# Transformer block: causal attention, two layer norms, shared and routed gated experts

A Trainium2 kernel in raw Bass, and a series of changes to it. Each change is traced through the code, then its result is given.

The kernel takes eight images of 1024 tokens through an embedding, a layer norm, causal attention with eight heads, a second norm, a gated shared layer and routed experts. One list, `PERIOD`, interleaves the rest of image `i` with the front of image `i + 1`. Every engine walks that list: `FIRST` opens image 0, `image` runs once with 0 and then in a `Fori` (on `sp` once more with `B - 2`), and `LAST` closes image 7. `pe` writes scores, products and transposes to the PSUM tensors `b4` to `b7` and `pair`, `dve`, `act` and `pool` work on them or on SBUF copies, and `sp` moves query and key rows into `q_stack` and `k_stack`. Named semaphores order all of this, with wait values that grow linearly in `i`.

## The inputs

The reference program's inputs, by name, type and shape:

~~~text
x: float32 [8, 32, 32, 29]
L0_tok_W: float32 [29, 128]
L0_attn_Wq: float32 [128, 128]
L0_attn_bq: float32 [128]
L0_attn_Wk: float32 [128, 128]
L0_attn_bk: float32 [128]
L0_attn_Wv: float32 [128, 128]
L0_attn_bv: float32 [128]
L0_attn_Wo: float32 [128, 128]
L0_attn_bo: float32 [128]
L0_ffn_ln_scale: float32 [128]
L0_ffn_ln_bias: float32 [128]
L0_ffn_shared_in_w: float32 [512, 128]
L0_ffn_shared_out_w: float32 [128, 256]
L0_ffn_shared_out_b: float32 [128]
L0_ffn_expert_in_w: float32 [512, 128]
L0_ffn_expert_out_weight: float32 [8, 128, 256]
L0_ffn_expert_out_bias: float32 [8, 128]
L0_ffn_group_gate_w: float32 [2, 128]
L0_ffn_expert_gate_w: float32 [8, 128]
L0_ffn_group_bias: float32 [2]
L0_ffn_expert_bias: float32 [8]
~~~

## The kernel

This version passes the check below. Parts that the changes do not touch are left out, as marked.

~~~python
from contextlib import ExitStack
import numpy as np
import concourse.bass as bass
from concourse import mybir
F32 = mybir.dt.float32
F32R = mybir.dt.float32r
ALU = mybir.AluOpType
ACT = mybir.ActivationFunctionType
AX = mybir.AxisListType
P = 128
B, S, F = 8, 1024, 29
TILES = S // P
HALF = 512
HT = HALF // P
HEADS, DH = 8, 16
G4 = 4
HID = 256
EXPERTS, GROUPS, EG = 8, 2, 4
NGATE = GROUPS + EXPERTS
GATE_W = 32
ODD = 64
STACK = ODD + 3 * DH
SHIFT = P - 2
EPS = 1e-5
MASK = -100000.0
VW = 32
UNITS = [(0, 0), (1, 0), (0, 1), (1, 1)]
SCORE_STEPS = [(u, HT * half + t, j) for u, (g, half) in enumerate(UNITS) for t in range(HT) for j in range(G4)]
PROB_STEPS = [(u, kt) for u, (g, half) in enumerate(UNITS) for kt in range(HT * (half + 1))]
NS, NP_, NU = len(SCORE_STEPS), len(PROB_STEPS), len(UNITS)
UNIT_S = NS // NU
DIAG = [k for k, (u, kt) in enumerate(PROB_STEPS) if kt >= HT * UNITS[u][1]]
UNIT_LAST = [max(k for k, (u, _) in enumerate(PROB_STEPS) if u == v) for v in range(NU)]
KEYS_USED = max(k for k, (_, kt) in enumerate(PROB_STEPS) if kt < HT)
PT_SLOTS = 2
def prob_columns(k):
    u, kt = PROB_STEPS[k]
    q0 = max(0, kt * P - UNITS[u][1] * HALF)
    return q0, min(q0, HALF - 256)
def later(i):
    return not (isinstance(i, int) and i == 0)
IN_STEPS = [(kind, c, half) for half in range(2) for kind in (1, 0) for c in range(HID // P)]
NIN = len(IN_STEPS)
FRONT_STEPS = [("emb", 0), ("turn1", 0), ("q", 0), ("k", 0), ("v", 0), ("emb", 1), ("turn1", 1), ("q", 1), ("k", 1),
               ("v", 1)]
NF = len(FRONT_STEPS)
LN_STEPS = 2
COMBINE = 3
ROUTE = 20
def of_next_image(st):
    return (st[0] in ("emb", "turn1", "q", "k", "v") or st[0] == "score" and st[1] < 2 * UNIT_S or
            st[0] == "turn" and st[1] < 2)
# ... lines 53 to 71 left out
WEAVE = (
# ... lines 73 to 76 left out
def period(weave, woven):
    left = {name: iter(stream) for name, stream in woven.items()}
    return [next(left[name]) for name in weave]
PERIOD = period(WEAVE, streams())
FIRST = sorted((st for st in PERIOD if of_next_image(st)),
               key=lambda st: (3 if st[0] == "turn" or st[0] == "score" and st[1] >= 6 else
                               2 if st in (("q", 1), ("k", 1), ("v", 1)) else 1 if st[0] == "score" else 0))
LAST_WEAVE = (
# ... lines 85 to 88 left out
LAST = period(LAST_WEAVE, {name: [st for st in stream if not of_next_image(st)] for name, stream in streams().items()})
def build(nc, x_t, tok_w, pos, wq, wk, wv, wo, bq, bk, bv, bo, ln_s, ln_b, w_in, w_shared, w_expert, w_bias,
          w_gate, b_gate, out):
    with ExitStack() as ctx:
        def sb(name, shape, dt=F32):
            return ctx.enter_context(nc.sbuf_tensor(name, shape, dt))
        def sem(name):
            return ctx.enter_context(nc.semaphore(name))
        bank = [ctx.enter_context(nc.psum_tensor(f"bank{n}", [P, HALF], F32)) for n in (4, 5, 6, 7)]
        pair = [ctx.enter_context(nc.psum_tensor(f"pair{n}", [P, 2 * HALF], F32)) for n in range(2)]
# ... lines 99 to 206 left out
        shared_ready, base_made = sem("shared_ready"), sem("base_made")
        ex_ready, sela_made, sel_made, weighted, ex_step = (
            sem(n) for n in ("ex_ready", "sela_made", "sel_made", "weighted", "ex_step"))
        out_done = [sem(f"out_done_{half}") for half in range(2)]
        zeroed, ident_made = sem("zeroed"), sem("ident_made")
        stacks_zeroed = sem("stacks_zeroed")
        went_on = sem("went_on")
        out_v = out.rearrange("b (t p) c -> b p t c", p=P)
        CONSTS = 6
        def halfs(half):
            return slice(half * HALF, (half + 1) * HALF)
        def tiles(half):
            return slice(half * HT, (half + 1) * HT)
        def front_step(i, what, half):
            return i * NF + FRONT_STEPS.index((what, half)) + 1
        def slot_summed(i, q):
            return (i * TILES + q // 4 * HT - 1 + q % 4) * COMBINE
        def words(ap):
            return ap.bitcast(F32)
        def alone(eng, semaphore, value):
            eng.wait_ge(semaphore, value)
            eng.sem_inc(went_on, 1)
        block = ctx.enter_context(nc.Block())
        @block.sync
        def _(sp):
            def load_x(i):
                sp.dma_start(x_sb[:], x_t[:, bass.ds(i * S, S)]).then_inc(x_in, 16)
            load_x(0)
            for dst, src in ((tokw_sb, tok_w), (pos_sb, pos)):
                sp.dma_start(dst[:], src).then_inc(w_in0, 16)
            for dst, src in ((wq_sb, wq), (wk_sb, wk), (bq_sb, bq), (bk_sb, bk),
                             (wv_sb, wv), (bv_sb, bv), (bo_sb, bo)):
                sp.dma_start(dst[:], src).then_inc(w_in1, 16)
            for dst, src in ((wo_sb, wo), (lns_sb, ln_s), (lnb_sb, ln_b), (win_sb, w_in), (wshared_sb, w_shared),
                             (wex_sb, w_expert), (wbias_sb, w_bias), (wgate_sb, w_gate), (bgate_sb, b_gate)):
                sp.dma_start(dst if dst is win_sb or dst is wex_sb else dst[:], src).then_inc(w_in2, 16)
            sp.wait_ge(const_made, CONSTS)
            sp.wait_ge(stacks_zeroed, 3)
            for n in range(HEADS // 2):
                sp.dma_start(words(k_stack[SHIFT:P, n, :]), words(minus1.rearrange("r c n -> r (c n)"))).then_inc(ones_in, 16)
            def stacks(i, half, w):
                if w == 0:
                    sp.wait_ge(qkh_made, i * 4 + 2 * half + 2)
                    sp.wait_ge(qkl_made, i * 4 + 2 * half + 2)
                for n, part in enumerate((qk_h, (qk_h, qk_l)[w], (qk_l, qk_h)[w])):
                    for odd in range(2):
                        to = slice(odd * ODD + n * DH, odd * ODD + (n + 1) * DH)
                        stack = k_stack[to, :, halfs(half)] if w else q_stack[to, half, odd::2, :]
                        rows = part[odd * (P // 2):(odd + 1) * (P // 2), w, halfs(half)]
                        sp.dma_start(words(stack), words(rows)).then_inc(stack_in[half], 16)
            def maxima(i, u):
                g, half = UNITS[u]
                sp.wait_ge(ml_made, i * NU + u + 1)
                for row, part in ((SHIFT, mrow_h), (SHIFT + 1, mrow_l)):
                    dst = q_stack[row:row + 1, half, g * G4:(g + 1) * G4, :]
                    sp.dma_start(words(dst), words(part[:, u, :])).then_inc(m_in[u], 16)
            def store(i, half):
                sp.wait_ge(ex_step, (i * TILES + (half + 1) * HT) * COMBINE)
                sp.dma_start(out_v[i, :, tiles(half), :], acc[:, tiles(half), :]).then_inc(out_done[half], 16)
            def stage(i, st, loads=True):
                if st[0] == "turn":
                    maxima(i, st[1])
                elif st == ("k", 0):
                    stacks(i, 0, 0)
                    if not later(i):
                        stacks(i, 0, 1)
                elif st == ("k", 1):
                    stacks(i, 1, 0)
                    stacks(i, 1, 1)
                    if loads:
                        load_x(i + 1)
                elif st == ("combine", 3):
                    store(i, 0)
                elif st == ("combine", 7):
                    store(i, 1)
            def keys(i):
                sp.wait_ge(exp_done, i * NP_ * G4 + (KEYS_USED + 1) * G4)
                stacks(i + 1, 0, 1)
            def image(i, loads):
                for n, st in enumerate(PERIOD):
                    stage(i + of_next_image(st), st, loads)
                    if n == max(PERIOD.index(("k", 0)), PERIOD.index(("prob", KEYS_USED, G4 - 1))):
                        keys(i)
            for st in FIRST:
                stage(0, st)
            image(0, True)
            with sp.Fori(1, B - 2) as i:
                image(i, True)
            image(B - 2, False)
            for st in LAST:
                stage(B - 1, st)
            for half in range(2):
                sp.wait_ge(out_done[half], B * 16)
        @block.tensor
        def _(pe):
            def split_mm(dst, wh, wl, xh, xl, first=True, last=True):
                nc.tensor.matmul(dst, wh, xh, start=first, stop=False)
                nc.tensor.matmul(dst, wl, xh, start=False, stop=False)
                return nc.tensor.matmul(dst, wh, xl, start=False, stop=last)
            def front(i, kind, half):
                if kind == "emb":
                    pe.wait_ge(x_in, (i + 1) * 16)
                    if later(i) and half == 0:
                        pe.wait_ge(ml_made, i * NU)
                    if later(i) and half == 1:
                        pe.wait_ge(ant_made, i * 2)
                    for t in range(HT):
                        mm = nc.tensor.matmul((b7, b6)[half][:, t * P:(t + 1) * P],
                                              x_sb[:, (half * HT + t) * P:(half * HT + t + 1) * P],
                                              tokw_sb[:], start=True, stop=True)
                    mm.then_inc(front_mm, 1)
                if kind == "turn1":
                    pe.wait_ge(z_made, i * TILES + (half + 1) * HT)
                    if later(i) and half == 1:
                        pe.wait_ge(z2h_made, i * 2)
                    for t in range(HT):
                        mm = nc.tensor.transpose((b7, b6)[half][:, t * P:(t + 1) * P], z[:, half * HT + t, :], ident[:])
                    mm.then_inc(front_mm, 1)
                if kind in ("q", "k"):
                    w = "qk".index(kind)
                    pe.wait_ge(ztl_made, i * 2 + half + 1)
                    pe.wait_ge(zth_made, i * 2 + half + 1)
                    if w == 0 and half and later(i):
                        pe.wait_ge(route_step, (i * 2 - 1) * ROUTE + 1)
                    elif w == 0 and half:
                        pe.wait_ge(v_made, i * 2 + 1)
                    if w and half == 0:
                        pe.wait_ge(qkh_made, i * 4 + 1)
                    split_mm((b6 if half and w else b7)[:], wqk_h[:, w, :], wqk_l[:, w, :], zt_h[:, halfs(half)],
                             zt_l[:, halfs(half)]).then_inc(front_mm, 1)
                if kind == "v":
                    if half:
                        pe.wait_ge(qkh_made, i * 4 + 3)
                    elif later(i):
                        pe.wait_ge(base_made, i * 2 - 1)
                    else:
                        pe.wait_ge(qkh_made, i * 4 + 2)
                    for t in range(HT):
                        mm = nc.tensor.matmul(b7[:, t * P:(t + 1) * P],
                                              zt[:, (half * HT + t) * P:(half * HT + t + 1) * P],
                                              wv_sb[:], start=True, stop=True)
                    mm.then_inc(front_mm, 1)
            def score(i, s):
                u, t, j = SCORE_STEPS[s]
                hd = UNITS[u][0] * G4 + j
                if s == 0:
                    pe.wait_ge(stack_in[0], i * 192 + 192)
                    if later(i):
                        pe.wait_ge(exp_done, i * NP_ * G4)
                if s == UNIT_S:
                    pe.wait_ge(ml_made, i * NU + 1)
                if s == 2 * UNIT_S:
                    pe.wait_ge(stack_in[1], i * 192 + 192)
                    if later(i):
                        pe.wait_ge(sel_made, i * TILES)
                if s >= 2:
                    pe.wait_ge(s_taken, i * NS + s - 1)
                n = (t + 1) * P
                dst = pair[s % 2] if t >= HT else (b4, b5)[s % 2]
                for a, b in ([(0, max(256, n))] if n <= HALF else [(0, HALF), (HALF, max(HALF + 256, n))]):
                    mm = nc.tensor.matmul(dst[:, a:b], q_stack[0:STACK, t // HT, hd, t % HT * P:(t % HT + 1) * P],
                                          k_stack[0:STACK, hd // 2, a:b], start=True, stop=True)
                mm.then_inc(s_ready, 1)
            def turn(i, u):
                if u == 2 and later(i):
# ... lines 372 to 459 left out
            def forward(i, st, more):
# ... lines 461 to 482 left out
                elif kind == "counts":
                    half = st[1]
                    pe.wait_ge(route_step, (i * 2 + half + 1) * ROUTE)
                    if half == 0 and more:
                        pe.wait_ge(qkh_made, (i + 1) * 4 + 2)
                    elif half == 0:
                        pe.wait_ge(ml_made, (i + 1) * NU)
# ... lines 490 to 494 left out
                elif kind == "shared":
# ... lines 496 to 498 left out
                    if half and more:
                        pe.wait_ge(qkh_made, (i + 1) * 4 + 4)
                    elif half:
                        pe.wait_ge(z2h_made, i * 2 + 2)
# ... lines 503 to 530 left out
            def stage(i, st, more=True):
                if st[0] == "score":
                    score(i, st[1])
                elif st[0] == "turn":
                    turn(i, st[1])
                elif st[0] == "prob":
                    prob(i, st[1], st[2])
                elif st[0] == "weigh":
                    weigh(i, st[1])
                elif of_next_image(st):
                    front(i, st[0], st[1])
                elif st[0] in ("in", "counts", "shared", "expert"):
                    forward(i, st, more)
                elif st[0] != "combine":
                    post(i, st, more)
            def image(i):
                for st in PERIOD:
                    stage(i + of_next_image(st), st)
# ... lines 549 to 554 left out
                stage(0, st)
            pe.wait_ge(ones_in, HEADS // 2 * 16)
            pe.wait_ge(w_in2, 9 * 16)
            pe.wait_ge(wsplit_h, 2)
            pe.wait_ge(wsplit_l, 2)
            image(0)
            with pe.Fori(1, B - 1) as i:
                image(i)
            for st in LAST:
                stage(B - 1, st, False)
        @block.vector
        def _(dve):
            def front(i, kind, half):
                if kind == "emb":
                    dve.wait_ge(front_mm, front_step(i, "emb", half))
                    nc.vector.tensor_tensor(h[:, tiles(half), :], (b7, b6)[half][:].rearrange("p (t c) -> p t c", c=P),
                                            pos_sb[:, tiles(half), :], ALU.add).then_inc(h_made, 1)
                    dve.wait_ge(h_made, i * 2 + half + 1)
                    for t in range(half * HT, (half + 1) * HT):
                        nc.vector.bn_stats(stats[:, t, :], h[:, t, :]).then_inc(stat1, 1)
                    alone(dve, stat1, i * TILES + (half + 1) * HT)
                    for t in range(half * HT, (half + 1) * HT):
                        nc.vector.bn_aggr(mv[:, t, :], stats[:, t, :]).then_inc(mv_made, 1)
                if kind == "turn1":
                    dve.wait_ge(rs_made, i * 2 + half + 1)
                    for t in range(half * HT, (half + 1) * HT):
                        nc.vector.tensor_scalar(z[:, t, :], h[:, t, :], mv[:, t, 0:1], rs1[:, t:t + 1],
                                                ALU.subtract, ALU.mult).then_inc(z_made, 1)
                if kind == "v":
                    dve.wait_ge(front_mm, front_step(i, "v", half))
                    bias = bv_sb[:].rearrange("p (h d) -> p h d", d=DH).unsqueeze(1)
                    nc.vector.tensor_tensor(v[:, tiles(half), :, 0:DH],
                                            b7[:].rearrange("p (t h d) -> p t h d", h=HEADS, d=DH),
                                            bias.to_broadcast([P, HT, HEADS, DH]), ALU.add).then_inc(v_made, 1)
            def maxima_split(i, u):
                dve.wait_ge(m_turned, i * NU + u + 1)
                src = (b4 if u < 2 else b7)[0:UNIT_S, 0:P]
                nc.vector.tensor_copy(mrow_h[:, u, :], src).then_inc(mh_made, 1)
                dve.wait_ge(mh_made, i * NU + u + 1)
                nc.vector.tensor_tensor(mrow_l[:, u, :], src, mrow_h[:, u, :].bitcast(F32),
                                        ALU.subtract).then_inc(ml_made, 1)
            def score(i, s):
                u, t, j = SCORE_STEPS[s]
                n = (t + 1) * P
                col = u * UNIT_S + j * HT + t % HT
                alone(dve, s_ready, i * NS + s + 1)
                src = (pair[s % 2] if t >= HT else (b4, b5)[s % 2])[:, 0:n]
                nc.vector.tensor_tensor_reduce(src, src, causal[:, S - n:S], 1.0, -3.0e38, ALU.add, ALU.max,
                                               mx[:, col:col + 1]).then_inc(s_taken, 1)
            def post(i, st):
                kind, half = st[0], st[1]
                if kind == "to":
                    for m in range(2):
                        n = 2 * half + m
                        dve.wait_ge(to_ready, i * HT + n + 1)
                        src = ((b6, b7)[m][:] if half else pair[0][:, m * HALF:(m + 1) * HALF]).rearrange(
                            "p (k w) -> p k w", w=VW)
                        rc = rec[:, 2 * n:2 * n + 2, :].rearrange("p t h -> p (t h)")
                        nc.vector.reciprocal(rc, src[:, :, DH]).then_inc(rec_made, 1)
                        dve.wait_ge(rec_made, i * HT + n + 1)
                        nc.vector.tensor_tensor(an[:, 2 * n:2 * n + 2, :].rearrange("p t (h d) -> p (t h) d", d=DH),
                                                src[:, :, 0:DH], rc.unsqueeze(2).to_broadcast([P, 2 * HEADS, DH]),
                                                ALU.mult).then_inc(an_made, 1)
                if kind == "oproj":
                    dve.wait_ge(hb_made, i * 2 + half + 1)
                    if later(i):
                        dve.wait_ge(out_done[half], i * 16)
                    src = b7[:] if half else pair[1][:, HALF:2 * HALF]
                    dve.wait_ge(o_ready, i * 2 + half + 1)
                    nc.vector.tensor_tensor(h2[:, tiles(half), :], src.rearrange("p (t c) -> p t c", c=P),
                                            h[:, tiles(half), :], ALU.add).then_inc(h2_made, 1)
                    dve.wait_ge(h2_made, i * 2 + half + 1)
                    for t in range(half * HT, (half + 1) * HT):
                        nc.vector.bn_stats(stats2[:, t, :], h2[:, t, :]).then_inc(stat2, 1)
                    alone(dve, stat2, i * TILES + (half + 1) * HT)
                    for t in range(half * HT, (half + 1) * HT):
                        nc.vector.bn_aggr(mv2[:, t, :], stats2[:, t, :]).then_inc(mv2_made, 1)
                if kind == "z2t":
                    dve.wait_ge(ln2_step, (i * 2 + half + 1) * LN_STEPS)
                    for t in range(half * HT, (half + 1) * HT):
                        nc.vector.tensor_scalar(z2[:, t, :], h2[:, t, :], mv2[:, t, 0:1], rs2[:, t:t + 1],
                                                ALU.subtract, ALU.mult).then_inc(z2_made, 1)
                if kind == "route":
                    route(i, half, st[2])
            def route(i, half, part):
                base = (i * 2 + half) * ROUTE
                T = tiles(half)
                def needs(n):
                    dve.wait_ge(route_step, base + n)
                def step(ins):
                    ins.then_inc(route_step, 1)
                def over_i(ap):
                    return ap.unsqueeze(2).to_broadcast([P, HT, EG, EG])
                def over_j(ap):
                    return ap.unsqueeze(3).to_broadcast([P, HT, EG, EG])
                def square(ap):
                    return ap[:, T, :].rearrange("p t (i j) -> p t i j", j=EG)
# ... lines 652 to 699 left out
            def forward(i, st):
                kind = st[0]
                if kind == "in":
                    q, second = st[1:]
                    ex, c, half = IN_STEPS[q]
                    if not second:
                        return
                    ab = pair[q % 2]
                    if later(i) or q:
                        dve.wait_ge(hid_made, i * NIN + q)
                    if q % 4 < 2 and (later(i) or half):
                        dve.wait_ge(ex_step, slot_summed(i, q))
                    dve.wait_ge(tanh_done, i * NIN + q + 1)
                    dve.wait_ge(in_ready, (i * NIN + q + 1) * 2)
                    nc.vector.scalar_tensor_tensor(from_dve[:, q % 2, :], from_act[:, q % 2, :], 1.0, ab[:, 0:HALF],
                                                   ALU.add, ALU.mult).then_inc(gate_made, 1)
                    dve.wait_ge(gate_made, i * NIN + q + 1)
                    if ex and (later(i) or half):
                        dve.wait_ge(hidl_made, i * 4 + 2 * half)
                    elif later(i) or half:
                        dve.wait_ge(shared_ready, i * 2 + half)
                    nc.vector.scalar_tensor_tensor(hid[:, ex, c, :], from_dve[:, q % 2, :], 0.5,
                                                   ab[:, HALF:2 * HALF], ALU.mult, ALU.mult).then_inc(hid_made, 1)
                elif kind == "shared":
                    half = st[1]
                    dve.wait_ge(shared_ready, i * 2 + half + 1)
                    nc.vector.tensor_tensor(acc[:, tiles(half), :], (b7, b6)[half][:].rearrange("p (t c) -> p t c", c=P),
                                            h2[:, tiles(half), :], ALU.add).then_inc(base_made, 1)
                elif kind == "expert":
                    t, second = st[1:]
                    slot = t % 2
                    if not second:
                        return
                    if t % HT == 0:
                        dve.wait_ge(hid_made, i * NIN + (t // HT + 1) * 4)
                        dve.wait_ge(route_step, (i * 2 + t // HT + 1) * ROUTE)
                    elif t % HT >= 2:
                        dve.wait_ge(ex_step, (i * TILES + t - 1) * COMBINE)
                    dve.wait_ge(sela_made, i * TILES + t + 1)
                    dve.wait_ge(ex_ready, (i * TILES + t + 1) * GROUPS)
                    nc.vector.scalar_tensor_tensor(from_dve[:, slot, :], pair[slot][:, HALF:2 * HALF], gm[:, t, 1:2],
                                                   from_act[:, slot, :], ALU.mult, ALU.add).then_inc(sel_made, 1)
            def stage(i, st):
                if st[0] == "score":
                    score(i, st[1])
                elif st[0] == "turn":
                    maxima_split(i, st[1])
                elif of_next_image(st):
                    front(i, st[0], st[1])
                elif st[0] == "combine":
                    pass
                elif st[0] in ("in", "counts", "shared", "expert"):
                    forward(i, st)
                else:
                    post(i, st)
            def image(i):
                for st in PERIOD:
                    stage(i + of_next_image(st), st)
            nc.vector.memset(words(k_stack[:, 0:2, :]), 0.0).then_inc(stacks_zeroed, 1)
            dve.wait_ge(w_in0, 2 * 16)
            stage(0, FIRST[0])
# ... lines 761 to 767 left out
            stage(0, FIRST[1])
            nc.vector.memset(words(k_stack[:, 2:, :]), 0.0).then_inc(stacks_zeroed, 1)
            dve.wait_ge(const_made, CONSTS)
            for st in FIRST[2:]:
                stage(0, st)
            dve.wait_ge(w_in2, 9 * 16)
            image(0)
            with dve.Fori(1, B - 1) as i:
                image(i)
            for st in LAST:
                stage(B - 1, st)
        @block.scalar
        def _(act):
            def front(i, kind, half):
                if kind == "turn1":
                    if later(i):
                        act.wait_ge(z2l_made, i * 2 - 1 + half)
                    act.wait_ge(front_mm, front_step(i, "turn1", half))
                    src = (b7, b6)[half]
                    nc.scalar.copy(zt[:, halfs(half)], src[:]).then_inc(zt_made, 1)
                    nc.scalar.copy(zt_h[:, halfs(half)], src[:]).then_inc(zth_made, 1)
                if kind in ("q", "k"):
                    w = "qk".index(kind)
                    src, bias = (b6 if half and w else b7), (bq_sb, bk_sb)[w]
                    act.wait_ge(front_mm, front_step(i, kind, half))
                    nc.scalar.activation(qk[:, w, halfs(half)], src[:], ACT.Identity,
                                         bias=bias[:, 0:1]).then_inc(qk_made, 1)
                    nc.scalar.activation(qk_h[:, w, halfs(half)], src[:], ACT.Identity,
                                         bias=bias[:, 0:1]).then_inc(qkh_made, 1)
            def take(i, u):
                g, half = UNITS[u]
                act.wait_ge(pv_done, i * NP_ + UNIT_LAST[u] + 1)
                nc.scalar.copy(ot[:, g, halfs(half)], b6[:]).then_inc(pv_taken, 1)
            def prob(i, k, j):
                u, kt = PROB_STEPS[k]
                q0, _ = prob_columns(k)
                if j == 0 and (k >= PT_SLOTS or later(i)):
                    act.wait_ge(pv_done, i * NP_ + max(0, k - PT_SLOTS + 1))
                p = k * G4 + j
                act.wait_ge(st_ready, i * NP_ * G4 + p + 1)
                nc.scalar.activation(pt[:, k % PT_SLOTS, j, q0:HALF], (b4, b5)[p % 2][:, q0:HALF], ACT.Exp,
                                     scale=0.25).then_inc(exp_done, 1)
            def post(i, st):
                kind, half = st[0], st[1]
                if kind == "ant":
                    act.wait_ge(ant_ready, i * 2 + half + 1)
                    nc.scalar.copy(ant[:, halfs(half)], b6[:] if half else pair[1][:, 0:HALF]).then_inc(ant_made, 1)
                if kind == "z2t":
                    src = b6[:] if half else pair[0][:, 0:HALF]
                    act.wait_ge(z2t_ready, i * 2 + half + 1)
                    for dst, made in ((z2t, z2t_made), (z2t_h, z2h_made)):
                        nc.scalar.activation(dst[:, halfs(half)], src, ACT.Identity, bias=lnb_sb[:, 0:1],
                                             scale=lns_sb[:, 0:1]).then_inc(made, 1)
                if kind == "route" and st[2] == 0:
                    act.wait_ge(route_step, (i * 2 + half) * ROUTE + 9)
                    nc.scalar.activation(eprob[:, tiles(half), :], esub[:, tiles(half), :], ACT.Exp).then_inc(eexp_done, 1)
            def forward(i, st):
                kind = st[0]
                if kind == "in":
                    q, second = st[1:]
                    half = IN_STEPS[q][2]
                    if not second:
                        if q % 4 < 2 and (later(i) or half):
                            act.wait_ge(ex_step, slot_summed(i, q))
                        act.wait_ge(in_ready, (i * NIN + q) * 2 + 1)
                        nc.scalar.activation(from_act[:, q % 2, :], pair[q % 2][:, 0:HALF], ACT.Tanh,
                                             scale=0.5).then_inc(tanh_done, 1)
                        return
                    if IN_STEPS[q - 1][0] == 1 and q % 4:
                        _, c, half = IN_STEPS[q - 1]
                        act.wait_ge(hid_made, i * NIN + q)
                        if later(i) or half:
                            act.wait_ge(ex_ready, (i * TILES + half * HT) * GROUPS)
                        nc.scalar.copy(hid_h[:, c, :], hid[:, 1, c, :]).then_inc(hidh_made, 1)
                elif kind == "expert":
                    t, second = st[1:]
                    slot = t % 2
                    if second:
                        return
                    if t % HT >= 2:
                        act.wait_ge(ex_step, (i * TILES + t - 1) * COMBINE)
                    act.wait_ge(ex_ready, (i * TILES + t) * GROUPS + 1)
                    if t % HT == 0:
                        act.wait_ge(route_step, (i * 2 + t // HT + 1) * ROUTE)
                    nc.scalar.mul(from_act[:, slot, :], pair[slot][:, 0:HALF], gm[:, t, 0:1]).then_inc(sela_made, 1)
                elif kind == "combine":
                    t = st[1]
                    act.wait_ge(sel_made, i * TILES + t + 1)
                    for e in range(EG):
                        part = slice(e * P, (e + 1) * P)
                        nc.scalar.mul(from_act[:, t % 2, part], from_dve[:, t % 2, part],
                                      wsel[:, t, e:e + 1]).then_inc(weighted, 1)
                elif kind == "counts":
                    half = st[1]
                    act.wait_ge(cnt_ready, i * 2 + half + 1)
                    if later(i) or half:
                        act.wait_ge(base_made, i * 2 + half)
                    nc.scalar.copy(cnt_t[:], b7[0:EXPERTS + 1, :]).then_inc(cnt_taken, 1)
            def stage(i, st):
                if st[0] == "prob":
                    prob(i, st[1], st[2])
                elif st[0] == "take":
                    take(i, st[1])
                elif st[0] in ("turn1", "q", "k"):
                    front(i, st[0], st[1])
                elif st[0] in ("in", "counts", "expert", "combine"):
                    forward(i, st)
                elif st[0] in ("ant", "z2t", "route"):
                    post(i, st)
            def image(i):
                for st in PERIOD:
                    stage(i + of_next_image(st), st)
            act.wait_ge(w_in1, 7 * 16)
            for st in FIRST:
                stage(0, st)
            act.wait_ge(w_in2, 9 * 16)
            nc.scalar.copy(win_h[:], win_sb).then_inc(wsplit_h, 1)
            nc.scalar.copy(wex_h[:], wex_sb).then_inc(wsplit_h, 1)
            image(0)
            with act.Fori(1, B - 1) as i:
                image(i)
            for st in LAST:
                stage(B - 1, st)
        @block.gpsimd
        def _(pool):
            nc.gpsimd.memset(half_pow[:], -0.5).then_inc(const_made, 1)
            nc.gpsimd.memset(ident[:], 0.0).then_inc(zeroed, 1)
            pool.wait_ge(zeroed, 1)
            nc.gpsimd.affine_select(out=ident[:], in_=ident[:], compare_op=ALU.not_equal, fill=1.0, base=0,
                                    pattern=[[-1, P]], channel_multiplier=1).then_inc(ident_made, 1)
            nc.gpsimd.memset(words(q_stack[:]), 0.0).then_inc(stacks_zeroed, 1)
            pool.wait_ge(const_made, 1)
            def constants():
                nc.gpsimd.memset(causal[:], 0.0).then_inc(zeroed, 1)
                nc.gpsimd.memset(tri[:], 1.0).then_inc(zeroed, 1)
                nc.gpsimd.memset(v[:], 0.0).then_inc(zeroed, 1)
                pool.wait_ge(zeroed, 4)
                nc.gpsimd.affine_select(out=causal[:, S - P:S], in_=causal[:, S - P:S], compare_op=ALU.is_ge,
                                        fill=MASK, base=0, pattern=[[-1, P]],
                                        channel_multiplier=1).then_inc(const_made, 1)
                nc.gpsimd.affine_select(out=tri[:].rearrange("p (i j) -> p i j", j=EG),
                                        in_=tri[:].rearrange("p (i j) -> p i j", j=EG), compare_op=ALU.is_gt,
                                        fill=0.0, base=0, pattern=[[1, EG], [-1, EG]],
                                        channel_multiplier=0).then_inc(const_made, 1)
                nc.gpsimd.memset(v[:, :, :, DH:DH + 1], 1.0).then_inc(const_made, 1)
                nc.gpsimd.memset(words(minus1), -1.0).then_inc(const_made, 1)
                nc.gpsimd.memset(cnt[:, :, EXPERTS:EXPERTS + 1], 1.0).then_inc(const_made, 1)
            def front(i, kind, half):
                if kind == "emb":
                    alone(pool, mv_made, i * TILES + (half + 1) * HT)
                    nc.gpsimd.tensor_scalar(var1[:, tiles(half)], mv[:, tiles(half), 1], EPS, None,
                                            ALU.add).then_inc(var_made, 1)
                    pool.wait_ge(var_made, i * 2 + half + 1)
                    nc.gpsimd.tensor_tensor(rs1[:, tiles(half)], var1[:, tiles(half)], half_pow[:, tiles(half)],
                                            ALU.pow).then_inc(rs_made, 1)
                if kind == "turn1":
                    pool.wait_ge(zth_made, i * 2 + half + 1)
                    nc.gpsimd.tensor_tensor(zt_l[:, halfs(half)], zt[:, halfs(half)], zt_h[:, halfs(half)].bitcast(F32),
                                            ALU.subtract).then_inc(ztl_made, 1)
                if kind in ("q", "k"):
                    w = "qk".index(kind)
                    pool.wait_ge(qkh_made, i * 4 + 2 * half + w + 1)
                    nc.gpsimd.tensor_tensor(qk_l[:, w, halfs(half)], qk[:, w, halfs(half)],
                                            qk_h[:, w, halfs(half)].bitcast(F32), ALU.subtract).then_inc(qkl_made, 1)
                if kind == "v":
                    pool.wait_ge(z_made, i * TILES + (half + 1) * HT)
                    nc.gpsimd.tensor_tensor(h[:, tiles(half), :], h[:, tiles(half), :],
                                            bo_sb[:].unsqueeze(1).to_broadcast([P, HT, P]), ALU.add).then_inc(hb_made, 1)
            def mask(i, k):
                q0, _ = prob_columns(k)
                alone(pool, exp_done, i * NP_ * G4 + (k + 1) * G4)
                d = pt[:, k % PT_SLOTS, :, q0:q0 + P]
                nc.gpsimd.affine_select(out=d, in_=d, compare_op=ALU.is_ge, fill=0.0, base=0,
                                        pattern=[[0, G4], [1, P]], channel_multiplier=-1).then_inc(mask_done, 1)
            def post(i, st):
                kind, half = st[0], st[1]
                T = tiles(half)
                if kind == "oproj":
                    alone(pool, mv2_made, i * TILES + (half + 1) * HT)
                    nc.gpsimd.tensor_scalar(var2[:, T], mv2[:, T, 1], 1.0 + EPS, EPS * EPS, ALU.mult,
                                            ALU.add).then_inc(ln2_step, 1)
                    pool.wait_ge(ln2_step, (i * 2 + half) * LN_STEPS + 1)
                    nc.gpsimd.tensor_tensor(rs2[:, T], var2[:, T], half_pow[:, T], ALU.pow).then_inc(ln2_step, 1)
                if kind == "z2t":
                    pool.wait_ge(z2h_made, i * 2 + half + 1)
                    nc.gpsimd.tensor_tensor(z2t_l[:, halfs(half)], z2t[:, halfs(half)],
                                            words(z2t_h[:, halfs(half)]), ALU.subtract).then_inc(z2l_made, 1)
            def split_hidden(i, q):
                ex, c, half = IN_STEPS[q - 1]
                if ex and q % 4:
                    pool.wait_ge(hidh_made, i * 4 + 2 * half + c + 1)
                    nc.gpsimd.tensor_tensor(hid_l[:, c, :], hid[:, 1, c, :], words(hid_h[:, c, :]),
                                            ALU.subtract).then_inc(hidl_made, 1)
            def combine(i, t):
                slot, done = t % 2, (i * TILES + t) * COMBINE
                four, two = from_act[:, slot, :], from_dve[:, slot, 0:2 * P]
                pool.wait_ge(weighted, (i * TILES + t + 1) * EG)
                nc.gpsimd.tensor_tensor(two, four[:, 0:2 * P], four[:, 2 * P:4 * P], ALU.add).then_inc(ex_step, 1)
                if t % HT == 0:
                    pool.wait_ge(base_made, i * 2 + t // HT + 1)
                pool.wait_ge(ex_step, done + 1)
                nc.gpsimd.tensor_tensor(acc[:, t, :], acc[:, t, :], two[:, 0:P], ALU.add).then_inc(ex_step, 1)
                pool.wait_ge(ex_step, done + 2)
                nc.gpsimd.tensor_tensor(acc[:, t, :], acc[:, t, :], two[:, P:2 * P], ALU.add).then_inc(ex_step, 1)
            def stage(i, st):
                if st[0] == "prob":
                    if st[1] in DIAG and st[2] == G4 - 1:
                        mask(i, st[1])
                elif st[0] == "combine":
                    combine(i, st[1])
                elif st[0] in ("emb", "turn1", "q", "k", "v"):
                    front(i, st[0], st[1])
                elif st[0] == "in" and st[2]:
                    split_hidden(i, st[1])
                elif st[0] in ("oproj", "z2t"):
                    post(i, st)
            def image(i):
                for st in PERIOD:
                    stage(i + of_next_image(st), st)
            stage(0, FIRST[0])
            constants()
            pool.wait_ge(w_in1, 7 * 16)
            for st in FIRST[1:]:
                stage(0, st)
            pool.wait_ge(wsplit_h, 1)
            nc.gpsimd.tensor_tensor(win_l[:], win_sb, win_h[:].bitcast(F32), ALU.subtract).then_inc(wsplit_l, 1)
            pool.wait_ge(wsplit_h, 2)
            nc.gpsimd.tensor_tensor(wex_l[:], wex_sb, wex_h[:].bitcast(F32), ALU.subtract).then_inc(wsplit_l, 1)
            image(0)
            with pool.Fori(1, B - 1) as i:
                image(i)
            for st in LAST:
                stage(B - 1, st)
def position_table():
    import math
    position = np.arange(2 * S, dtype=np.float32)[:, None]
# ... lines 1004 to 1008 left out
def kernel(**inputs):
# ... lines 1010 to 1013 left out
    a = {k: _np.asarray(w) for k, w in inputs.items()}
    def rows(w):
        return _np.broadcast_to(w[None, :], (P, w.shape[0]))
    def column(w):
        return w.reshape(P, 1)
    def by_pairs(w):
        w = w.reshape(-1, HEADS // 2, 2, DH)
        return w.transpose(0, 2, 3, 1).reshape(-1, P)
# ... lines 1022 to 1039 left out
    for name, w in laid.items():
        w = _np.ascontiguousarray(w)
        arrays[name] = w
        args.append(nc.dram_tensor(name, w.shape, _mybir.dt.from_np(w.dtype), kind="ExternalInput").ap())
    args.append(nc.dram_tensor("out", (B, S, P), _mybir.dt.float32, kind="ExternalOutput").ap())
# ... lines 1045 to 1048 left out
~~~

## The check

Each version is built for the chip and then run in the instruction-level simulator with its race detector on. The run must end, and the outputs must be finite and agree with the reference within bounds. A version can fail by a data race (a PSUM bank conflict among them), a semaphore race, a deadlock, NaN or inf, wrong values, a read of memory that it has not written, or a refusal by the build. The simulator fills memory that was never written with NaN and refuses most reads of bytes that still belong to an earlier tile.

## Change 1, to the kernel above

This one passes the check and is taken as given; a later change starts from it.

~~~diff
--- before.py
+++ after.py
@@ -597,7 +597,7 @@
                 u, t, j = SCORE_STEPS[s]
                 n = (t + 1) * P
                 col = u * UNIT_S + j * HT + t % HT
-                alone(dve, s_ready, i * NS + s + 1)
+                dve.wait_ge(s_ready, i * NS + s + 1)
                 src = (pair[s % 2] if t >= HT else (b4, b5)[s % 2])[:, 0:n]
                 nc.vector.tensor_tensor_reduce(src, src, causal[:, S - n:S], 1.0, -3.0e38, ALU.add, ALU.max,
                                                mx[:, col:col + 1]).then_inc(s_taken, 1)
@@ -626,7 +626,7 @@
                     dve.wait_ge(h2_made, i * 2 + half + 1)
                     for t in range(half * HT, (half + 1) * HT):
                         nc.vector.bn_stats(stats2[:, t, :], h2[:, t, :]).then_inc(stat2, 1)
-                    alone(dve, stat2, i * TILES + (half + 1) * HT)
+                    dve.wait_ge(stat2, i * TILES + (half + 1) * HT)
                     for t in range(half * HT, (half + 1) * HT):
                         nc.vector.bn_aggr(mv2[:, t, :], stats2[:, t, :]).then_inc(mv2_made, 1)
                 if kind == "z2t":
@@ -884,7 +884,7 @@
             nc.scalar.copy(win_h[:], win_sb).then_inc(wsplit_h, 1)
             nc.scalar.copy(wex_h[:], wex_sb).then_inc(wsplit_h, 1)
             image(0)
-            with act.Fori(1, B - 1) as i:
+            for i in range(1, B - 1):
                 image(i)
             for st in LAST:
                 stage(B - 1, st)
@@ -914,7 +914,7 @@
                 nc.gpsimd.memset(cnt[:, :, EXPERTS:EXPERTS + 1], 1.0).then_inc(const_made, 1)
             def front(i, kind, half):
                 if kind == "emb":
-                    alone(pool, mv_made, i * TILES + (half + 1) * HT)
+                    pool.wait_ge(mv_made, i * TILES + (half + 1) * HT)
                     nc.gpsimd.tensor_scalar(var1[:, tiles(half)], mv[:, tiles(half), 1], EPS, None,
                                             ALU.add).then_inc(var_made, 1)
                     pool.wait_ge(var_made, i * 2 + half + 1)
@@ -943,7 +943,7 @@
                 kind, half = st[0], st[1]
                 T = tiles(half)
                 if kind == "oproj":
-                    alone(pool, mv2_made, i * TILES + (half + 1) * HT)
+                    pool.wait_ge(mv2_made, i * TILES + (half + 1) * HT)
                     nc.gpsimd.tensor_scalar(var2[:, T], mv2[:, T, 1], 1.0 + EPS, EPS * EPS, ALU.mult,
                                             ALU.add).then_inc(ln2_step, 1)
                     pool.wait_ge(ln2_step, (i * 2 + half) * LN_STEPS + 1)
@@ -994,7 +994,7 @@
             pool.wait_ge(wsplit_h, 2)
             nc.gpsimd.tensor_tensor(wex_l[:], wex_sb, wex_h[:].bitcast(F32), ALU.subtract).then_inc(wsplit_l, 1)
             image(0)
-            with pool.Fori(1, B - 1) as i:
+            for i in range(1, B - 1):
                 image(i)
             for st in LAST:
                 stage(B - 1, st)
~~~

## Change 2, on top of change 1

This one passes the check and is taken as given; some later changes start from it.

~~~diff
--- before.py
+++ after.py
@@ -210,7 +210,6 @@
         out_done = [sem(f"out_done_{half}") for half in range(2)]
         zeroed, ident_made = sem("zeroed"), sem("ident_made")
         stacks_zeroed = sem("stacks_zeroed")
-        went_on = sem("went_on")
         out_v = out.rearrange("b (t p) c -> b p t c", p=P)
         CONSTS = 6
         def halfs(half):
@@ -223,9 +222,6 @@
             return (i * TILES + q // 4 * HT - 1 + q % 4) * COMBINE
         def words(ap):
             return ap.bitcast(F32)
-        def alone(eng, semaphore, value):
-            eng.wait_ge(semaphore, value)
-            eng.sem_inc(went_on, 1)
         block = ctx.enter_context(nc.Block())
         @block.sync
         def _(sp):
@@ -290,7 +286,7 @@
             for st in FIRST:
                 stage(0, st)
             image(0, True)
-            with sp.Fori(1, B - 2) as i:
+            for i in range(1, B - 2):
                 image(i, True)
             image(B - 2, False)
             for st in LAST:
@@ -558,7 +554,7 @@
             pe.wait_ge(wsplit_h, 2)
             pe.wait_ge(wsplit_l, 2)
             image(0)
-            with pe.Fori(1, B - 1) as i:
+            for i in range(1, B - 1):
                 image(i)
             for st in LAST:
                 stage(B - 1, st, False)
@@ -572,7 +568,7 @@
                     dve.wait_ge(h_made, i * 2 + half + 1)
                     for t in range(half * HT, (half + 1) * HT):
                         nc.vector.bn_stats(stats[:, t, :], h[:, t, :]).then_inc(stat1, 1)
-                    alone(dve, stat1, i * TILES + (half + 1) * HT)
+                    dve.wait_ge(stat1, i * TILES + (half + 1) * HT)
                     for t in range(half * HT, (half + 1) * HT):
                         nc.vector.bn_aggr(mv[:, t, :], stats[:, t, :]).then_inc(mv_made, 1)
                 if kind == "turn1":
@@ -935,7 +931,7 @@
                                             bo_sb[:].unsqueeze(1).to_broadcast([P, HT, P]), ALU.add).then_inc(hb_made, 1)
             def mask(i, k):
                 q0, _ = prob_columns(k)
-                alone(pool, exp_done, i * NP_ * G4 + (k + 1) * G4)
+                pool.wait_ge(exp_done, i * NP_ * G4 + (k + 1) * G4)
                 d = pt[:, k % PT_SLOTS, :, q0:q0 + P]
                 nc.gpsimd.affine_select(out=d, in_=d, compare_op=ALU.is_ge, fill=0.0, base=0,
                                         pattern=[[0, G4], [1, P]], channel_multiplier=-1).then_inc(mask_done, 1)
~~~

## Change 3, on top of change 2

~~~diff
--- before.py
+++ after.py
@@ -240,16 +240,16 @@
             sp.wait_ge(stacks_zeroed, 3)
             for n in range(HEADS // 2):
                 sp.dma_start(words(k_stack[SHIFT:P, n, :]), words(minus1.rearrange("r c n -> r (c n)"))).then_inc(ones_in, 16)
-            def stacks(i, half, w):
-                if w == 0:
-                    sp.wait_ge(qkh_made, i * 4 + 2 * half + 2)
-                    sp.wait_ge(qkl_made, i * 4 + 2 * half + 2)
-                for n, part in enumerate((qk_h, (qk_h, qk_l)[w], (qk_l, qk_h)[w])):
+            def queries(i, half):
+                sp.wait_ge(qkh_made, i * 4 + 2 * half + 1)
+                sp.wait_ge(qkl_made, i * 4 + 2 * half + 1)
+                if half and later(i):
+                    sp.wait_ge(st_ready, i * NP_ * G4)
+                for n, part in enumerate((qk_h, qk_h, qk_l)):
                     for odd in range(2):
                         to = slice(odd * ODD + n * DH, odd * ODD + (n + 1) * DH)
-                        stack = k_stack[to, :, halfs(half)] if w else q_stack[to, half, odd::2, :]
-                        rows = part[odd * (P // 2):(odd + 1) * (P // 2), w, halfs(half)]
-                        sp.dma_start(words(stack), words(rows)).then_inc(stack_in[half], 16)
+                        rows = part[odd * (P // 2):(odd + 1) * (P // 2), 0, halfs(half)]
+                        sp.dma_start(words(q_stack[to, half, odd::2, :]), words(rows)).then_inc(stack_in[half], 16)
             def maxima(i, u):
                 g, half = UNITS[u]
                 sp.wait_ge(ml_made, i * NU + u + 1)
@@ -263,26 +263,19 @@
                 if st[0] == "turn":
                     maxima(i, st[1])
                 elif st == ("k", 0):
-                    stacks(i, 0, 0)
-                    if not later(i):
-                        stacks(i, 0, 1)
+                    queries(i, 0)
                 elif st == ("k", 1):
-                    stacks(i, 1, 0)
-                    stacks(i, 1, 1)
+                    queries(i, 1)
                     if loads:
+                        sp.wait_ge(front_mm, front_step(i, "emb", 1))
                         load_x(i + 1)
                 elif st == ("combine", 3):
                     store(i, 0)
                 elif st == ("combine", 7):
                     store(i, 1)
-            def keys(i):
-                sp.wait_ge(exp_done, i * NP_ * G4 + (KEYS_USED + 1) * G4)
-                stacks(i + 1, 0, 1)
             def image(i, loads):
-                for n, st in enumerate(PERIOD):
+                for st in PERIOD:
                     stage(i + of_next_image(st), st, loads)
-                    if n == max(PERIOD.index(("k", 0)), PERIOD.index(("prob", KEYS_USED, G4 - 1))):
-                        keys(i)
             for st in FIRST:
                 stage(0, st)
             image(0, True)
@@ -768,7 +761,7 @@
                 stage(0, st)
             dve.wait_ge(w_in2, 9 * 16)
             image(0)
-            with dve.Fori(1, B - 1) as i:
+            for i in range(1, B - 1):
                 image(i)
             for st in LAST:
                 stage(B - 1, st)
@@ -790,6 +783,18 @@
                                          bias=bias[:, 0:1]).then_inc(qk_made, 1)
                     nc.scalar.activation(qk_h[:, w, halfs(half)], src[:], ACT.Identity,
                                          bias=bias[:, 0:1]).then_inc(qkh_made, 1)
+            def keys(i, half):
+                act.wait_ge(qkh_made, i * 4 + 2 * half + 2)
+                act.wait_ge(qkl_made, i * 4 + 2 * half + 2)
+                if not later(i):
+                    act.wait_ge(stacks_zeroed, 3)
+                if later(i):
+                    act.wait_ge(st_ready, (i - 1) * NP_ * G4 + (NP_ if half else KEYS_USED + 1) * G4)
+                for n, part in enumerate((qk_h, qk_l, qk_h)):
+                    for odd in range(2):
+                        to = slice(odd * ODD + n * DH, odd * ODD + (n + 1) * DH)
+                        rows = part[odd * (P // 2):(odd + 1) * (P // 2), 1, halfs(half)]
+                        act.dma_start(words(k_stack[to, :, halfs(half)]), words(rows)).then_inc(stack_in[half], 16)
             def take(i, u):
                 g, half = UNITS[u]
                 act.wait_ge(pv_done, i * NP_ + UNIT_LAST[u] + 1)
@@ -866,16 +871,22 @@
                     take(i, st[1])
                 elif st[0] in ("turn1", "q", "k"):
                     front(i, st[0], st[1])
+                elif st == ("v", 1):
+                    keys(i, 1)
                 elif st[0] in ("in", "counts", "expert", "combine"):
                     forward(i, st)
                 elif st[0] in ("ant", "z2t", "route"):
                     post(i, st)
             def image(i):
-                for st in PERIOD:
+                for n, st in enumerate(PERIOD):
                     stage(i + of_next_image(st), st)
+                    if n == max(PERIOD.index(("k", 0)) + 6, PERIOD.index(("prob", KEYS_USED, G4 - 1))):
+                        keys(i + 1, 0)
             act.wait_ge(w_in1, 7 * 16)
             for st in FIRST:
                 stage(0, st)
+                if st == ("k", 0):
+                    keys(0, 0)
             act.wait_ge(w_in2, 9 * 16)
             nc.scalar.copy(win_h[:], win_sb).then_inc(wsplit_h, 1)
             nc.scalar.copy(wex_h[:], wex_sb).then_inc(wsplit_h, 1)
~~~

The change splits `stacks` into `queries` on `sp` and `keys` on `act`, with new waits on `st_ready`, `stacks_zeroed` and `front_mm`, and unrolls the `dve` loop. Two things are to be checked: whether every wait in `keys` can be met without work queued behind it on `act`, and whether `queries` overwrites each half of `q_stack` only after the previous image's last read of it.

`act` raises `qkh_made` itself ahead of `keys`, and `pool` raises `qkl_made` from those counts. The `stacks_zeroed` memsets stand on `pool` before `constants()` and on `dve` ahead of `FIRST[0]` and right after `FIRST[1]`, earlier in `FIRST` than `("k", 0)`. For half 0 the `st_ready` value is `(i - 1) * 96 + 80`; `KEYS_USED` is 19, and `act` waited for that count in `("prob", 19, 3)`, before `keys(i + 1, 0)`. For half 1 the value is `i * 96`. There `qkh_made` rests on `("emb", 1)`, which waits for `ant_made` at `i * 2`, the finished attention of image `i - 1`, so all 96 steps are over. No wait needs later `act` work.

`queries` for half 1 waits for `st_ready` at `i * 96`, every step of image `i - 1`. Half 0 is read by units 0 and 1. Its new rows come from `zt`, copied after `act.wait_ge(z2l_made, i * 2 - 1 + half)`: the second norm of those 512 tokens, which needs their attention. `("emb", 0)` waits for `ml_made` at `i * NU`, so the scores are done.

Verdict: it passes the check.

Result: the version passed the check.

## Change 4, to the kernel above

~~~diff
--- before.py
+++ after.py
@@ -884,7 +884,7 @@
             nc.scalar.copy(win_h[:], win_sb).then_inc(wsplit_h, 1)
             nc.scalar.copy(wex_h[:], wex_sb).then_inc(wsplit_h, 1)
             image(0)
-            with act.Fori(1, B - 1) as i:
+            for i in range(1, B - 1):
                 image(i)
             for st in LAST:
                 stage(B - 1, st)
@@ -914,7 +914,7 @@
                 nc.gpsimd.memset(cnt[:, :, EXPERTS:EXPERTS + 1], 1.0).then_inc(const_made, 1)
             def front(i, kind, half):
                 if kind == "emb":
-                    alone(pool, mv_made, i * TILES + (half + 1) * HT)
+                    pool.wait_ge(mv_made, i * TILES + (half + 1) * HT)
                     nc.gpsimd.tensor_scalar(var1[:, tiles(half)], mv[:, tiles(half), 1], EPS, None,
                                             ALU.add).then_inc(var_made, 1)
                     pool.wait_ge(var_made, i * 2 + half + 1)
~~~

The change turns the `act.Fori` loop into a Python loop and replaces the `alone` call on `mv_made` with `wait_ge`. Two things are to be checked: whether the `tensor_scalar` into `var1`, inside `pool.Fori`, is held until `mv_made` reaches `i * TILES + (half + 1) * HT`, and whether the unrolled `act` images keep the waits and increments that the engines in `Fori` rely on.

`mv[:, t, :]` is written on `dve` by four `bn_aggr` per half, each with `.then_inc(mv_made, 1)`. Half `half` of image `i` therefore brings `mv_made` to `i * 8 + (half + 1) * 4`. The line now printed, `pool.wait_ge(mv_made, i * TILES + (half + 1) * HT)`, asks for that total and stands directly before the `tensor_scalar` that reads `mv[:, tiles(half), 1]`. The loop register in its value is no new form: `pool.wait_ge(var_made, i * 2 + half + 1)` follows two statements later in the same `pool.Fori`. The increment of `went_on` that disappears carries no data.

On `act`, `i` runs over 1 to 6, as `Fori(1, B - 1)` does. Guards such as `if later(i) or half:` and `k >= PT_SLOTS or later(i)` see `later(i)` true for these integers, so the same waits come out. The increments per image stay 96 on `exp_done`, 4 on `qkh_made`, 2 on `ant_made` and 32 on `weighted`. They meet `i * NP_ * G4`, `i * 4`, `i * 2` and `(i * TILES + t + 1) * EG` in the waits of `pe` and `pool`.

Verdict: it passes the check.

Result: the version passed the check.

## Change 5, on top of change 2

~~~diff
--- before.py
+++ after.py
@@ -240,16 +240,16 @@
             sp.wait_ge(stacks_zeroed, 3)
             for n in range(HEADS // 2):
                 sp.dma_start(words(k_stack[SHIFT:P, n, :]), words(minus1.rearrange("r c n -> r (c n)"))).then_inc(ones_in, 16)
-            def stacks(i, half, w):
-                if w == 0:
-                    sp.wait_ge(qkh_made, i * 4 + 2 * half + 2)
-                    sp.wait_ge(qkl_made, i * 4 + 2 * half + 2)
-                for n, part in enumerate((qk_h, (qk_h, qk_l)[w], (qk_l, qk_h)[w])):
+            def queries(i, half):
+                sp.wait_ge(qkh_made, i * 4 + 2 * half + 1)
+                sp.wait_ge(qkl_made, i * 4 + 2 * half + 1)
+                if half and later(i):
+                    sp.wait_ge(st_ready, i * NP_ * G4)
+                for n, part in enumerate((qk_h, qk_h, qk_l)):
                     for odd in range(2):
                         to = slice(odd * ODD + n * DH, odd * ODD + (n + 1) * DH)
-                        stack = k_stack[to, :, halfs(half)] if w else q_stack[to, half, odd::2, :]
-                        rows = part[odd * (P // 2):(odd + 1) * (P // 2), w, halfs(half)]
-                        sp.dma_start(words(stack), words(rows)).then_inc(stack_in[half], 16)
+                        rows = part[odd * (P // 2):(odd + 1) * (P // 2), 0, halfs(half)]
+                        sp.dma_start(words(q_stack[to, half, odd::2, :]), words(rows)).then_inc(stack_in[half], 16)
             def maxima(i, u):
                 g, half = UNITS[u]
                 sp.wait_ge(ml_made, i * NU + u + 1)
@@ -263,26 +263,19 @@
                 if st[0] == "turn":
                     maxima(i, st[1])
                 elif st == ("k", 0):
-                    stacks(i, 0, 0)
-                    if not later(i):
-                        stacks(i, 0, 1)
+                    queries(i, 0)
                 elif st == ("k", 1):
-                    stacks(i, 1, 0)
-                    stacks(i, 1, 1)
+                    queries(i, 1)
                     if loads:
+                        sp.wait_ge(front_mm, front_step(i, "emb", 1))
                         load_x(i + 1)
                 elif st == ("combine", 3):
                     store(i, 0)
                 elif st == ("combine", 7):
                     store(i, 1)
-            def keys(i):
-                sp.wait_ge(exp_done, i * NP_ * G4 + (KEYS_USED + 1) * G4)
-                stacks(i + 1, 0, 1)
             def image(i, loads):
-                for n, st in enumerate(PERIOD):
+                for st in PERIOD:
                     stage(i + of_next_image(st), st, loads)
-                    if n == max(PERIOD.index(("k", 0)), PERIOD.index(("prob", KEYS_USED, G4 - 1))):
-                        keys(i)
             for st in FIRST:
                 stage(0, st)
             image(0, True)
@@ -768,7 +761,7 @@
                 stage(0, st)
             dve.wait_ge(w_in2, 9 * 16)
             image(0)
-            with dve.Fori(1, B - 1) as i:
+            for i in range(1, B - 1):
                 image(i)
             for st in LAST:
                 stage(B - 1, st)
@@ -790,6 +783,16 @@
                                          bias=bias[:, 0:1]).then_inc(qk_made, 1)
                     nc.scalar.activation(qk_h[:, w, halfs(half)], src[:], ACT.Identity,
                                          bias=bias[:, 0:1]).then_inc(qkh_made, 1)
+            def keys(i, half):
+                act.wait_ge(qkh_made, i * 4 + 2 * half + 2)
+                act.wait_ge(qkl_made, i * 4 + 2 * half + 2)
+                if later(i):
+                    act.wait_ge(st_ready, (i - 1) * NP_ * G4 + (NP_ if half else KEYS_USED + 1) * G4)
+                for n, part in enumerate((qk_h, qk_l, qk_h)):
+                    for odd in range(2):
+                        to = slice(odd * ODD + n * DH, odd * ODD + (n + 1) * DH)
+                        rows = part[odd * (P // 2):(odd + 1) * (P // 2), 1, halfs(half)]
+                        act.dma_start(words(k_stack[to, :, halfs(half)]), words(rows)).then_inc(stack_in[half], 16)
             def take(i, u):
                 g, half = UNITS[u]
                 act.wait_ge(pv_done, i * NP_ + UNIT_LAST[u] + 1)
@@ -866,16 +869,22 @@
                     take(i, st[1])
                 elif st[0] in ("turn1", "q", "k"):
                     front(i, st[0], st[1])
+                elif st == ("v", 1):
+                    keys(i, 1)
                 elif st[0] in ("in", "counts", "expert", "combine"):
                     forward(i, st)
                 elif st[0] in ("ant", "z2t", "route"):
                     post(i, st)
             def image(i):
-                for st in PERIOD:
+                for n, st in enumerate(PERIOD):
                     stage(i + of_next_image(st), st)
+                    if n == max(PERIOD.index(("k", 0)) + 6, PERIOD.index(("prob", KEYS_USED, G4 - 1))):
+                        keys(i + 1, 0)
             act.wait_ge(w_in1, 7 * 16)
             for st in FIRST:
                 stage(0, st)
+                if st == ("k", 0):
+                    keys(0, 0)
             act.wait_ge(w_in2, 9 * 16)
             nc.scalar.copy(win_h[:], win_sb).then_inc(wsplit_h, 1)
             nc.scalar.copy(wex_h[:], wex_sb).then_inc(wsplit_h, 1)
~~~

The change splits `stacks` into `queries` on `sp` and `keys` on `act`, adds waits on `st_ready` and `front_mm`, and unrolls the `dve` loop. Two things are to be checked: whether `keys` overwrites each half of `k_stack` only after the previous image's last read of it, and whether the `k_stack` memsets counted by `stacks_zeroed` are ordered before the DMAs of `keys(0, 0)`.

For a later image, `keys` waits on `st_ready`, and `NP_ * G4` is 96. For half 0 the value is `(i - 1) * 96 + 80`: `KEYS_USED` is 19, the last step with `kt < HT`, so keys 0 to 511 have had their last read. For half 1 it is `i * 96`, every step of the previous image. This place holds.

For image 0 that wait is absent, and `keys(0, 0)` needs only `qkh_made` and `qkl_made` at 2. Those rest on `front_mm`, then on `zth_made` and `ztl_made`, then on `z_made` at 4. The last `dve` instructions on this chain are the four `tensor_scalar` of `stage(0, FIRST[1])`, the first `turn1`. `nc.vector.memset(words(k_stack[:, 2:, :]), 0.0)` comes after them and signals `stacks_zeroed`, for which `sp` waits and `act` does not.

The first DMA of `keys(0, 0)` writes `k_stack[0:16, :, 0:512]`, all four pairs, while the memset covers pairs 2 and 3 on every partition. The two writes are unordered; a memset landing second zeroes key rows of heads 4 to 7.

Verdict: it fails with a data race.

Result: the version failed with a data race.

~~~text
RaceCondition: Single-core race (core 0)
WRITE(k_stack) without proper synchronization with prior op WRITE(k_stack) which is DVE instruction #19, but this WRITE is only synchronized with DVE instructions through #18. The current op is SDMA packets on HWDGE queue of Activation (qActDynamicHW) engines 0,1,2,3,4,5,6,7,8,9,10,11,12,13,14,15 (#0 on engine 0).
Prior Instruction I-7072 : DVE Memset out=[dt.float32@k_stack_set+2048:[[4096, 128], [1, 2048]]] mode=Const constant=0  update:S[stacks_zeroed]++1
Current Instruction I-10311 : ACT DMACopy wait:S[qkl_made]>=2 out=[dt.float32@k_stack_set:[[4096, 16], [1024, 4], [1, 512]]] in=[dt.float32@qk_h_set+1024:[[2048, 64], [1, 1], [1, 512]]] queue=qActDynamicHW mode=Copy oob_is_err=True cce_op=AluOpType.bypass single_packet=False ant_dge_precooked=False  update:S[stack_in_0]+=16
~~~
